# A change to a kernel

A Trainium2 kernel in raw Bass. Each change is traced through the code before it is run; then its result is given, and at the end why.

## The inputs

From the reference program:

~~~python
kernel_name = 'mk_conv_attn_hybrid_d2_conv_nchw256_fb07f7'
~~~

The reference program's inputs, by name, type and shape:

~~~text
x: float32 [2, 256, 48, 48]
L0_conv_q_w: float32 [512, 256]
L0_conv_k_w: float32 [512, 256]
L0_conv_v_w: float32 [512, 256]
L0_conv_out_w: float32 [256, 512]
L0_conv_lambda_q1: float32 [8, 32]
L0_conv_lambda_k1: float32 [8, 32]
L0_conv_lambda_q2: float32 [8, 32]
L0_conv_lambda_k2: float32 [8, 32]
L0_conv_rms_scale: float32 [1, 1, 64]
L1_attn_qkv_w: float32 [256, 768]
L1_attn_qkv_b: float32 [768]
L1_attn_o_w: float32 [256, 256]
L1_attn_o_b: float32 [256]
L1_attn_ffn_w1: float32 [256, 1024]
L1_attn_ffn_b1: float32 [1024]
L1_attn_ffn_w2: float32 [1024, 256]
L1_attn_ffn_b2: float32 [256]
L1_attn_rq_w: float32 [256, 256]
L1_attn_rq_b: float32 [256]
L1_attn_rk_w: float32 [256, 256]
L1_attn_rk_b: float32 [256]
L1_attn_rv_w: float32 [256, 256]
L1_attn_rv_b: float32 [256]
L1_attn_ro_w: float32 [256, 256]
L1_attn_ro_b: float32 [256]
L1_attn_cg_w: float32 [512, 256]
L1_attn_cg_b: float32 [256]
L1_attn_ln1_g: float32 [256]
L1_attn_ln1_b: float32 [256]
L1_attn_ln2_g: float32 [256]
L1_attn_ln2_b: float32 [256]
L1_attn_ln3_g: float32 [256]
L1_attn_ln3_b: float32 [256]
L1_ffn_attention_mask: float32 [8, 1, 1, 4096]
L1_ffn_wr: float32 [256, 1]
L1_ffn_br: float32 [1]
L1_ffn_w1: float32 [256, 1024]
L1_ffn_b1: float32 [1024]
L1_ffn_w2: float32 [1024, 256]
L1_ffn_b2: float32 [256]
~~~

## The kernel

This version passes the check below. Parts that the changes do not touch are left out, as marked.

~~~python
import math
from contextlib import ExitStack
import concourse.bass as bass
from concourse import mybir
F32 = mybir.dt.float32
F32R = mybir.dt.float32r
BF16 = mybir.dt.bfloat16
ALU = mybir.AluOpType
ACT = mybir.ActivationFunctionType
AX = mybir.AxisListType
P = 128
B = 2
C = 256
KC = C // P
N = 48 * 48
T = 384
NC = N // T
SUB = T // P
NT = N // P
H0 = 8
HD = 32
VD = 2 * HD
# ... lines 23 to 28 left out
    def __init__(self, eng, sem, base=0):
        self.eng, self.sem, self.base, self.n = eng, sem, base, 0
    def link(self, ins, pad=None):
# ... lines 32 to 36 left out
def tools(nc, ctx, tag):
    def sb(name, shape, dt=F32):
        return ctx.enter_context(nc.sbuf_tensor(f"{tag}_{name}", shape, dt))
    def ps(name, shape):
        return ctx.enter_context(nc.psum_tensor(f"{tag}_{name}", shape, F32))
    used = []
    def sem(name):
        used.append(ctx.enter_context(nc.semaphore(f"{tag}_{name}")))
        return used[-1]
# ... lines 46 to 53 left out
def norm_and_project(nc, x, wqk, wv, gmat, qk_hi, qk_lo, v_rows):
    MQK = 4 * C // P
    QB, VB = 4, 3
    with ExitStack() as ctx:
        sb, ps, sem = tools(nc, ctx, "proj")
# ... lines 59 to 74 left out
        hi = [sb(f"hi{i}", [P, MQK, T], F32R) for i in range(2)]
        lo = [sb(f"lo{i}", [P, MQK, T], F32R) for i in range(2)]
# ... lines 77 to 196 left out
def differential_attention(nc, qk_hi, qk_lo, v_rows, lambdas, ident, fold, o_rows):
    PARTS = 3
# ... lines 199 to 201 left out
    BANKS = 3
    PBUF = 6
    LOADS = 2 * 2 * PARTS + 1
# ... lines 205 to 207 left out
    SCALE = HD ** -0.5
    on_dve = [g for g in range(STEPS) if g % 4 == 3]
    on_pool = [g for g in range(STEPS) if g not in on_dve]
    ND, NPOOL = len(on_dve) - 1, len(on_pool) - 1
    with ExitStack() as ctx:
        sb, ps, sem = tools(nc, ctx, "diff")
        ks = [[sb(f"ks{i}{j}", [ROWS + 1, N], F32R) for j in range(2)] for i in range(2)]
        qs = [[sb(f"qs{i}{j}", [ROWS + 1, N], F32R) for j in range(2)] for i in range(2)]
        vs = [sb(f"vs{i}", [P, NT, 2, VD]) for i in range(2)]
        q_now = sb("q_now", [ROWS, 2, T], F32R)
        probs = [sb(f"probs{i}", [P, 2 * T]) for i in range(PBUF)]
# ... lines 219 to 222 left out
        maxes = sb("maxes", [P, 2 * SUB, NC])
        neg_max = sb("neg_max", [P, 2 * SUB])
        out_sb = sb("out", [P, T])
        recip = sb("recip", [P, T])
        normed = sb("normed", [P, T])
# ... lines 228 to 237 left out
        scores = [ps(f"scores{i}", [P, 512]) for i in range(BANKS)]
        max_ps = [ps(f"max{i}", [P, 512]) for i in range(BANKS)]
        out_ps = ps("out_ps", [P, 512])
        misc = ps("misc", [P, 512])
        s_const, s_ones, s_lam, s_lamexp, s_lamready = (sem(n) for n in (
            "const", "ones", "lam_step", "lam_exp", "lam_ready"))
        s_ld = [sem(f"loaded{i}") for i in range(2)]
        s_vs, s_qnow = sem("values_ready"), sem("q_now_ready")
        s_st, s_exp, s_pv, s_accp, s_accd = (sem(n) for n in (
            "scores_mm", "exp_done", "pv_mm", "sum_pool_done", "sum_dve_done"))
        s_mx, s_red, s_neg, s_rows, s_row = (sem(n) for n in (
            "max_mm", "max_taken", "neg_max_ready", "rows_mm", "rows_placed"))
        s_oev, s_l, s_rec, s_norm, s_comb, s_cout, s_st_o = (sem(n) for n in (
            "out_taken", "sums_mm", "recip_done", "normed_ready", "combined_mm", "combined_taken", "stored"))
# ... lines 252 to 255 left out
        def units_at(g):
            return list(range(sum(per_step[:g]), sum(per_step[:g + 1])))
        with nc.Block() as block:
# ... lines 259 to 285 left out
            def _(pe):
# ... lines 287 to 293 left out
                def score_step(par, q, c, g):
                    if g == 0:
                        pe.wait_ge(s_row, q * 2 + 2)
                    for j in range(2):
                        pe.wait_ge(s_exp, (q * STEPS + g) * 2 + j + 1)
                        pe.matmul(scores[(2 * g + j) % BANKS][:, 0:T], ks[par][j][:, g * P:(g + 1) * P],
                                  qs[par][j][:, bass.ds(c * T, T)], start=True, stop=True).then_inc(s_st, 1)
                def max_unit(par, q1, u):
                    j, s, k = u // (SUB * NC), u // NC % SUB, u % NC
                    if u % (SUB * NC) == 0:
                        pe.wait_ge(s_qnow, q1 * 2 + j + 1)
                    pe.wait_ge(s_red, q1 * UNITS + u + 1)
                    pe.matmul(max_ps[u % BANKS][:, 0:T], q_now[:, j, s * P:(s + 1) * P],
                              ks[par][j][0:ROWS, k * T:(k + 1) * T], start=True, stop=True).then_inc(s_mx, 1)
                def pv_step(par, q, g, n=None):
                    if g == 0 and n is not None:
                        pe.wait_ge(s_vs, n + 1)
                    if g == 0:
                        pe.wait_ge(s_oev, q)
                    pe.wait_ge(s_exp, (q * STEPS + g) * 2 + 2 + BANKS)
                    for j in range(2):
                        mm = pe.matmul(out_ps[64 * j:64 * j + VD, 0:T], vs[par][:, g, j, :],
                                       probs[g % PBUF][:, j * T:(j + 1) * T], start=g == 0, stop=g == STEPS - 1,
                                       tile_position=(0, 64 * j))
                    mm.then_inc(s_pv, 1)
                def rows(q1, first=False):
                    if not first:
                        pe.wait_ge(s_cout, q1 - 1)
                    pe.wait_ge(s_neg, q1 + 1)
                    for j in range(2):
                        for s in range(SUB):
                            mm = pe.matmul(misc[32 * j:32 * j + 1, s * P:(s + 1) * P],
                                           neg_max[:, j * SUB + s:j * SUB + s + 1], ident_sb[:],
                                           start=True, stop=True, tile_position=(0, 32 * j))
                    mm.then_inc(s_rows, 1)
                def sums(q):
                    pe.wait_ge(s_row, q * 2 + 4)
                    pe.wait_ge(s_accp, (q + 2) * NPOOL)
                    pe.wait_ge(s_accd, (q + 2) * ND)
                    for j in range(2):
                        for k, part in enumerate((sum_pool, sum_dve)):
                            mm = pe.matmul(misc[64 * j:64 * j + VD, 0:T], ones[:],
                                           part[:, j * T:(j + 1) * T], start=k == 0, stop=k == 1,
                                           tile_position=(0, 64 * j))
                    mm.then_inc(s_l, 1)
# ... lines 339 to 341 left out
                def slot(par, q, c, next_par, n=None):
                    for g in range(STEPS):
                        units = units_at(g)
# ... lines 345 to 376 left out
            def _(act):
# ... lines 378 to 389 left out
                def take_out(q):
                    act.wait_ge(s_norm, q + 1)
                    act.wait_ge(s_pv, (q + 1) * STEPS + PBUF)
                    act.activation(out_sb[:], out_ps[:, 0:T], ACT.Copy).then_inc(s_oev, 1)
# ... lines 394 to 400 left out
                def slot(par, q, next_par, c1, n_prev, c_prev):
                    for g in range(STEPS):
# ... lines 403 to 408 left out
                        lap = 1 if g >= PBUF else 0
# ... lines 410 to 445 left out
            def _(dve):
# ... lines 447 to 469 left out
                def max_unit(q1, u):
                    dve.wait_ge(s_mx, (q1 + 1) * UNITS + u + 1)
                    dve.tensor_reduce(maxes[:, u // NC:u // NC + 1, u % NC], max_ps[u % BANKS][:, 0:T], AX.X,
                                      ALU.max).then_inc(s_red, 1)
                def negate(q1):
                    dve.wait_ge(s_rows, q1)
                    dve.wait_ge(s_red, q1 * UNITS + UNITS + BANKS)
                    dve.tensor_reduce(neg_max[:], maxes[:], AX.X, ALU.max, negate=True).then_inc(s_neg, 1)
                def add_up(q, g):
# ... lines 479 to 483 left out
                    acc = probs[on_dve[0] % PBUF] if i == 1 else run_dve
                    to = sum_dve if i == ND else run_dve
                    dve.tensor_tensor(to[:], acc[:], probs[g % PBUF][:], ALU.add).then_inc(s_accd, 1)
                def invert(q, s):
                    if s == 0:
                        dve.wait_ge(s_l, q + 1)
                        dve.wait_ge(s_norm, q + 1)
                    dve.reciprocal(recip[:, s * P:(s + 1) * P], misc[:, s * P:(s + 1) * P]).then_inc(s_rec, 1)
                def normalise(q):
                    dve.wait_ge(s_oev, q + 1)
                    dve.wait_ge(s_rec, (q + 1) * SUB)
                    dve.tensor_tensor(normed[:], out_sb[:], recip[:], ALU.mult).then_inc(s_norm, 1)
# ... lines 496 to 531 left out
            def _(pool):
                pool.sem_inc(s_accp, 2 * NPOOL)
                pool.memset(sum_pool[:], 1.0).then_inc(s_ones, 1)
                def slot(q):
                    for i, g in enumerate(on_pool):
                        if i == 0:
                            continue
                        pool.wait_ge(s_exp, (q * STEPS + g) * 2 + 2 + BANKS)
                        pool.wait_ge(s_accp, (q + 1) * NPOOL + i - 1)
                        acc = probs[on_pool[0] % PBUF] if i == 1 else run_pool
                        to = sum_pool if i == NPOOL else run_pool
                        pool.tensor_tensor(to[:], acc[:], probs[g % PBUF][:], ALU.add).then_inc(s_accp, 1)
# ... lines 544 to 547 left out
def head_norm_and_layer1_inputs(nc, a, o_rows, t_rows, a_t, qk_hi, qk_lo, v_rows):
    MO = 2 * C // P
    MQK = 2 * C // P
    with ExitStack() as ctx:
        sb, ps, sem = tools(nc, ctx, "mid")
# ... lines 553 to 575 left out
        hi = [sb(f"hi{i}", [P, MQK, T], F32R) for i in L]
        lo = [sb(f"lo{i}", [P, MQK, T], F32R) for i in L]
# ... lines 578 to 580 left out
        s_ld = [sem(f"loaded{i}") for i in L]
# ... lines 582 to 589 left out
        with nc.Block() as block:
            @block.sync
            def _(sp):
                for i in L:
                    sp.sem_inc(s_st_t[i], 1)
                    sp.sem_inc(s_st_q[i], 1)
                    sp.sem_inc(s_st_v[i], 1)
                for dst, src in ((wo, a["out_w"]), (wqk, a["wqk1"]), (wv, a["wv1"]), (qk_bias, a["qk_bias1"]),
                                 (to_heads, a["to_heads"]), (from_heads, a["from_heads"]),
                                 (mean_mat, a["mean_mat"]), (gain, a["rms_scale"])):
                    sp.dma_start(dst[:], src).then_inc(s_w, 16)
                sp.dma_start(v_bias[:], a["v_bias1"].partition_broadcast(P)).then_inc(s_w, 16)
                with sp.Fori(0, NC) as c:
                    cols = bass.ds(c * T, T)
                    for i in L:
                        sp.wait_ge(s_t, nth(c, i))
                        for h in range(2):
                            sp.dma_start(o_in[i][h * VD:(h + 1) * VD, :, :],
                                         o_rows[:, bass.ds(1 + i * H0 + h, MO, step=2), cols]
                                         ).then_inc(s_ld[i], 16)
                        sp.dma_start(x_in[i][:], a["x"][i].rearrange("(k p) n -> p k n", p=P)[:, :, cols]
                                     ).then_inc(s_ld[i], 16)
# ... lines 612 to 617 left out
                    for i in L:
                        sp.wait_ge(s_lo, nth(c, i) * MQK)
                        sp.dma_start(qk_hi[i].rearrange("(m p) n -> p m n", p=P)[:, :, cols],
                                     hi[i][:].bitcast(F32)).then_inc(s_st_q[i], 16)
                        sp.dma_start(qk_lo[i].rearrange("(m p) n -> p m n", p=P)[:, :, cols],
                                     lo[i][:].bitcast(F32)).then_inc(s_st_q[i], 16)
# ... lines 624 to 632 left out
            def _(pe):
# ... lines 634 to 682 left out
            def _(act):
                act.wait_ge(s_eps, 1)
                act.wait_ge(s_w, 16 * 9)
                with act.Fori(0, NC) as c:
                    for i in L:
                        act.wait_ge(s_ld[i], (c + 1) * 48)
# ... lines 689 to 699 left out
                    for i in L:
                        act.wait_ge(s_st_q[i], c * 32 + 1)
                        for m in range(MQK):
                            act.wait_ge(s_qk, nth(c, i) * MQK - (MQK - 1) + m)
                            act.activation(hi[i][:, m, :], bank[i][m][:, 0:T], ACT.Identity,
                                           bias=qk_bias[:, m:m + 1]).then_inc(s_hi, 1)
            @block.vector
            def _(dve):
                dve.sem_inc(s_t, B)
                dve.sem_inc(s_vout, B)
                dve.memset(eps[:], LN_EPS).then_inc(s_eps, 1)
                dve.wait_ge(s_w, 16 * 9)
                dve.tensor_scalar(gain[:], gain[:], 1.0 - LAMBDA_INIT, None, ALU.mult).then_inc(s_gain, 1)
                dve.wait_ge(s_gain, 1)
                with dve.Fori(0, NC) as c:
                    for i in L:
                        dve.wait_ge(s_hstd, nth(c, i))
                        dve.reciprocal(h_rstd[i][:], h_std[i][:]).then_inc(s_hrstd, 1)
                    for i in L:
                        dve.wait_ge(s_bc, nth(c, i))
                        for m in range(MO):
                            ins = dve.scalar_tensor_tensor(out=o_norm[i][:, m, :], in0=o_in[i][:, m, :],
                                                           scalar=gain[:, 0:1], in1=bank[i][m][:, 0:T],
                                                           op0=ALU.mult, op1=ALU.mult)
                        ins.then_inc(s_onorm, 1)
                    for i in L:
                        dve.wait_ge(s_y, nth(c, i))
                        dve.wait_ge(s_st_t[i], c * 32 + 1)
                        for k in range(KC):
                            ins = dve.tensor_tensor(t[i][:, k, :], x_in[i][:, k, :], bank[i][k][:, 0:T], ALU.add)
# ... lines 730 to 733 left out
                            ins = dve.tensor_tensor(dev[i][:, k, :], t[i][:, k, :], bank[i][2][:, 0:T], ALU.subtract)
                        ins.then_inc(s_dev, 1)
                    for i in L:
                        dve.wait_ge(s_std, nth(c, i))
                        dve.reciprocal(rstd[i][:], std[i][:]).then_inc(s_rstd, 1)
                        dve.wait_ge(s_rstd, nth(c, i))
                        for k in range(KC):
                            ins = dve.tensor_tensor(ln[i][:, k, :], dev[i][:, k, :], rstd[i][:], ALU.mult)
                        ins.then_inc(s_ln, 1)
                    for i in L:
                        for m in range(MQK):
                            dve.wait_ge(s_hi, nth(c, i) * MQK - (MQK - 1) + m)
                            dve.scalar_tensor_tensor(out=lo[i][:, m, :], in0=bank[i][m][:, 0:T],
                                                     scalar=qk_bias[:, m:m + 1], in1=hi[i][:, m, :].bitcast(F32),
                                                     op0=ALU.add, op1=ALU.subtract).then_inc(s_lo, 1)
                    for i in L:
                        dve.wait_ge(s_v, nth(c, i))
                        dve.wait_ge(s_st_v[i], c * 16 + 1)
                        for s in range(SUB):
                            ins = dve.tensor_tensor(v_out[i][:, s, :], bank[i][s][:, 0:C], v_bias[:], ALU.add)
                        ins.then_inc(s_vout, 1)
# ... lines 755 to 786 stand in the diff
        normed = [sb(f"normed{i}", [P, T]) for i in range(2)]
        ones = sb("ones", [P, DH])
        ident_sb = sb("ident", [P, P])
# ... lines 790 to 801 stand in the diff
        s_oev, s_l, s_rec, s_norm = (sem(n) for n in ("out_taken", "sums_mm", "recip_done", "normed_ready"))
        s_store = [sem(f"stored{i}") for i in range(2)]
        with nc.Block() as block:
            @block.sync
            def _(sp):
# ... lines 807 to 839 stand in the diff
                pe.sem_inc(s_rows, 1)
# ... lines 841 to 996 stand in the diff
                for s in range(SUB):
                    ins = pool.affine_select(out=mask_q[:, s, :], in_=mask_q[:, s, :], compare_op=ALU.is_ge,
                                             fill=MASKED, base=s * P, pattern=[[-1, T]], channel_multiplier=1)
                ins.then_inc(s_mask, 1)
                for s in range(SUB):
# ... lines 1002 to 1016 stand in the diff
    LNS = 3
    WEIGHTS = 24
    with ExitStack() as ctx:
        sb, ps, sem = tools(nc, ctx, "rec")
        L = range(B)
        w = {n: sb(n, [P, KC, C]) for n in ("o_w", "rq_w", "rk_w", "rv_w", "ro_w")}
        w["cg_w"] = sb("cg_w", [P, 2 * KC, C])
        w["ffn_w1"] = sb("ffn_w1", [P, KC, 4 * C])
        w["ffn_w2"] = sb("ffn_w2", [P, FF, C])
        cols = {n: sb(n, [P, KC]) for n in ("o_b", "rq_b", "rk_b", "ro_b", "cg_b", "ffn_b2", "ln1_g", "ln1_b",
                                            "ln2_g", "ln2_b", "ln3_g", "ln3_b")}
        cols["ffn_b1"] = sb("ffn_b1", [P, FF])
        rv_bias = sb("rv_bias", [P, C])
        mean_mat = sb("mean_mat", [P, P])
        ident = sb("ident", [P, P])
        half_cg_b = sb("half_cg_b", [P, KC])
        eps = sb("eps", [P, 1])
        tri = sb("tri", [P, 2 * T])
        gain = [cols["ln1_g"], cols["ln2_g"], cols["ln3_g"]]
        bias = [cols["ln1_b"], cols["ln2_b"], cols["ln3_b"]]
# ... lines 1037 to 1039 left out
        res, par, dev, sq, nm, dn, seq, mrg, t2 = (per_lane(n, [P, KC, T]) for n in (
            "res", "par", "dev", "sq", "nm", "dn", "seq", "mrg", "t2"))
# ... lines 1042 to 1046 left out
        at = [[sb(f"at{i}{k}", [P, 2 * T]) for k in range(2)] for i in L]
        state = per_lane("state", [P, KC, P])
        bank = [[ps(f"bank{i}{k}", [P, 512]) for k in range(4)] for i in L]
        s_w, s_set = sem("weights"), sem("set_up")
        s_ld = [sem(f"loaded{i}") for i in L]
        s_st = [sem(f"stored{i}") for i in L]
# ... lines 1053 to 1057 left out
        (s_a, s_at, s_oe, s_upd, s_num, s_den, s_state, s_rden, s_rec, s_ro, s_gate, s_th, s_diff, s_gated, s_mrg,
# ... lines 1059 to 1067 left out
        def project(pe, to, weight, src, tiles, m):
            for k in range(tiles):
                mm = pe.matmul(to[:, 0:T], weight[:, k, m * P:(m + 1) * P], src(k), start=k == 0, stop=k == tiles - 1)
            return mm
        with nc.Block() as block:
            @block.sync
            def _(sp):
                for i in L:
                    sp.sem_inc(s_st[i], 1)
                loads = [(w[n], a[n]) for n in w] + [(cols[n], a[n]) for n in cols] + [
                    (mean_mat, a["mean_mat"]), (ident, a["ident"])]
                assert len(loads) + 1 == WEIGHTS
                for dst, src in loads:
                    sp.dma_start(dst[:], src).then_inc(s_w, 16)
                sp.dma_start(rv_bias[:], a["rv_b"].partition_broadcast(P)).then_inc(s_w, 16)
                with sp.Fori(0, NC) as c:
                    at_c = bass.ds(c * T, T)
                    for i in L:
                        sp.wait_ge(s_t2, nth(c, i))
                        for dst, src in ((o, o_t), (x, a_t), (t, t_t)):
                            sp.dma_start(dst[i][:], src[i].rearrange("(k p) n -> p k n", p=P)[:, :, at_c]
                                         ).then_inc(s_ld[i], 16)
                    for i in L:
                        sp.wait_ge(s_t2, nth(c + 1, i))
                        sp.dma_start(t2_t[i].rearrange("(k p) n -> p k n", p=P)[:, :, at_c], t2[i][:]
                                     ).then_inc(s_st[i], 16)
                for i in L:
                    sp.wait_ge(s_st[i], NC * 16 + 1)
            @block.tensor
            def _(pe):
# ... lines 1098 to 1113 left out
                with pe.Fori(0, NC) as c:
                    for i in L:
                        pe.wait_ge(s_ld[i], (c + 1) * 48)
# ... lines 1117 to 1143 left out
                    for h in range(HN):
                        half, base = h // 2, DH * (h % 2)
                        rows = slice(base, base + DH)
# ... lines 1147 to 1174 left out
                    for i in L:
                        pe.wait_ge(s_rec, nth(c, i))
# ... lines 1177 to 1202 left out
            def _(act):
                act.wait_ge(s_w, 16 * WEIGHTS)
                act.wait_ge(s_set, 6)
                act.sem_inc(s_num, B)
                act.activation(half_cg_b[:], cols["cg_b"][:], ACT.Copy, scale=0.5).then_inc(s_cgb, 1)
# ... lines 1208 to 1259 left out
            def _(dve):
# ... lines 1261 to 1354 left out
            def _(pool):
# ... lines 1356 to 1360 left out
def routed_ffn(nc, a, t_t, logits, base_t, delta_t):
    FF = 4 * C // P
    WEIGHTS = 7
    with ExitStack() as ctx:
        sb, ps, sem = tools(nc, ctx, "ffn")
# ... lines 1366 to 1378 left out
        row = [sb(f"row{i}", [1, T]) for i in L]
        bank = [[ps(f"bank{i}{k}", [P, 512]) for k in range(4)] for i in L]
        s_w, s_set = sem("weights"), sem("set_up")
        s_ld = [sem(f"loaded{i}") for i in L]
        s_st = [sem(f"stored{i}") for i in L]
        (s_mean, s_dev, s_sq, s_var, s_std, s_rstd, s_x, s_logit, s_row, s_base, s_h, s_gelu, s_f, s_delta) = (
            sem(n) for n in ("mean_mm", "dev_ready", "dev_squared", "var_mm", "std_ready", "rstd_ready", "x_ready",
                             "logit_mm", "row_ready", "base_ready", "hidden_mm", "hidden_ready", "ffn_mm",
                             "delta_ready"))
        with nc.Block() as block:
            @block.sync
            def _(sp):
# ... lines 1391 to 1414 left out
            def _(pe):
# ... lines 1416 to 1454 left out
            def _(act):
# ... lines 1456 to 1482 left out
            def _(dve):
# ... lines 1484 to 1504 left out
def select_and_merge(nc, logits, factors, ident, base_t, delta_t, out):
    KEPT = N // 2 - 1
    with ExitStack() as ctx:
        sb, ps, sem = tools(nc, ctx, "pick")
        L = range(B)
        row = [sb(f"row{i}", [P, N]) for i in L]
# ... lines 1511 to 1517 left out
        before = sb("before", [P, P])
# ... lines 1519 to 1527 left out
        s_ld, s_in = [sem(f"loaded{i}") for i in L], [sem(f"tokens_loaded{i}") for i in L]
# ... lines 1529 to 1612 left out
    qk_hi = nc.dram_tensor("qk_hi", (B, 4 * C, N), F32).ap()
    qk_lo = nc.dram_tensor("qk_lo", (B, 4 * C, N), F32).ap()
    v_rows = nc.dram_tensor("v_rows", (B * N, 2 * C), F32).ap()
# ... lines 1616 to 1690 left out
~~~

## The check

Each version is built for the chip and then run in the instruction-level simulator with its race detector on. The run must end, and the outputs must be finite and agree with the reference within bounds. A version can fail by a data race, a semaphore race, a deadlock, NaN or inf, wrong values, a read of memory that it has not written, or a refusal by the build. The simulator fills memory that was never written with NaN and refuses most reads of bytes that still belong to an earlier tile.

## Change 1, to the kernel above

~~~diff
--- before.py
+++ after.py
@@ -755,32 +755,61 @@
 def causal_attention(nc, qk_hi, qk_lo, v_rows, ident, o_t):
     HN, DH = 4, C // 4
     PAIRS = HN // 2
+    BANKS = 3
     PBUF = 6
-    LOADS = 2 * 6 + 1
+    KV_LOADS, Q_LOADS = 7, 6
     SCALE = DH ** -0.5
     MASKED = -3e38
-    steps = [SUB * (c + 1) for c in range(NC)]
-    first = [sum(steps[:c]) for c in range(NC + 1)]
-    units = [[(j, s, list(range(k, min(k + 2, c + 1)))) for j in range(2) for s in range(SUB)
-              for k in range(0, c + 1, 2)] for c in range(NC)]
-    ufirst = [sum(len(u) for u in units[:c]) for c in range(NC + 1)]
-    adds = [n - 1 for n in steps]
-    afirst = [sum(adds[:c]) for c in range(NC + 1)]
-    at_step = [(c, g) for c in range(NC) for g in range(steps[c])]
-    def units_at(c, g):
-        n = len(units[c + 1])
-        return [u for u in range(n) if u * steps[c] // n == g]
+    assert B == 2 and PAIRS == 2
+    SLOTS = PAIRS * NC
+    steps = [SUB * (z % NC + 1) for z in range(SLOTS)]
+    first = [sum(steps[:z]) for z in range(SLOTS + 1)]
+    at_step = [(z, g) for z in range(SLOTS) for g in range(steps[z])]
+    LAP = first[SLOTS]
+    units = [[(j, s, k) for j in range(2) for s in range(SUB) for k in range(z % NC + 1)] for z in range(SLOTS)]
+    ufirst = [sum(len(u) for u in units[:z]) for z in range(SLOTS + 1)]
+    ULAP = ufirst[SLOTS]
+    afirst = [sum(n - 1 for n in steps[:z]) for z in range(SLOTS + 1)]
+    ALAP = afirst[SLOTS]
+    PIECES = (0, 2), (2, NC)
+    plan = [([], [], []) for _ in range(LAP)]
+    pair_steps, ahead = first[NC], len(units[0]) + len(units[1])
+    for z in range(SLOTS):
+        par, c = divmod(z, NC)
+        n = ufirst[NC] - ahead
+        for u in range(len(units[z])):
+            k = ufirst[z] - par * ufirst[NC] + u
+            if c < 2:
+                at = (par - 1) * pair_steps + first[NC - 1] + k * (steps[NC - 1] - 2) // ahead
+            else:
+                at = par * pair_steps + (k - ahead) * (first[NC - 1] - 1) // n
+            lap = 1 if at < 0 else 0
+            plan[at % LAP][0].append((lap, z, u))
+        plan[at % LAP][1].append((lap, z))
+        plan[(at + 1) % LAP][2].append((lap, z))
+        assert at + 1 < first[z]
+    def sums_step(z):
+        return min(2, z % NC * 2)
+    def thirds_at(z, g):
+        s = g - sums_step(z) - 1
+        last = steps[z] - sums_step(z) - 2
+        return [k for k in range(SUB) if min(k, last) == s]
+    sums_at = [first[z] + sums_step(z) for z in range(1, SLOTS)] + [LAP]
+    def rows_before(z):
+        return sum(len(plan[at][2]) for at in range(min(sums_at[z] + 1, LAP)))
+    def sums_before(at):
+        return sum(1 for x in sums_at if x < at)
     with ExitStack() as ctx:
         sb, ps, sem = tools(nc, ctx, "causal")
-        ka = [sb(f"ka{j}", [P, N], F32R) for j in range(2)]
-        kb = [sb(f"kb{j}", [DH + 1, N], F32R) for j in range(2)]
+        ka = [[sb(f"ka{i}{j}", [P, N], F32R) for j in range(2)] for i in range(2)]
+        kb = [[sb(f"kb{i}{j}", [DH + 1, N], F32R) for j in range(2)] for i in range(2)]
         qa = [sb(f"qa{j}", [P, N], F32R) for j in range(2)]
         qb = [sb(f"qb{j}", [DH + 1, N], F32R) for j in range(2)]
-        vs = sb("vs", [P, NT, 2, DH])
+        vs = [sb(f"vs{i}", [P, NT, 2, DH]) for i in range(2)]
         probs = [sb(f"probs{i}", [P, 2 * T]) for i in range(PBUF)]
         run_sum = sb("run_sum", [P, 2 * T])
         row_sum = sb("row_sum", [P, 2 * T])
-        maxes = sb("maxes", [P, 2 * SUB, 3])
+        maxes = [sb(f"maxes{i}", [P, 2 * SUB, NC]) for i in range(2)]
         neg_max = sb("neg_max", [P, 2 * SUB])
         out_sb = sb("out", [P, T])
         recip = sb("recip", [P, T])
@@ -790,12 +819,13 @@
         ident_bf = sb("ident_bf", [P, P], BF16)
         mask_q = sb("mask_q", [P, SUB, T], BF16)
         mask_k = sb("mask_k", [P, SUB, T], BF16)
-        scores = [ps(f"scores{i}", [P, 2, 512]) for i in range(2)]
-        max_ps = ps("max", [P, 2, 512])
+        scores = [ps(f"scores{i}", [P, 512]) for i in range(BANKS)]
+        max_ps = [ps(f"max{i}", [P, 512]) for i in range(BANKS)]
         out_ps = ps("out_ps", [P, 512])
         misc = ps("misc", [P, 512])
         s_const, s_ones, s_zero, s_mask = sem("const"), sem("ones"), sem("mask_zeroed"), sem("masks_ready")
-        s_ld = [sem(f"loaded{c}") for c in range(NC)]
+        s_kv = [[sem(f"keys_loaded{i}{k}") for k in range(2)] for i in range(2)]
+        s_q = [sem(f"queries_loaded{c}") for c in range(NC)]
         s_st, s_exp, s_pv, s_acc = (sem(n) for n in ("scores_mm", "exp_done", "pv_mm", "row_sum_done"))
         s_mx, s_red, s_neg, s_rows, s_row = (sem(n) for n in (
             "max_mm", "max_taken", "neg_max_ready", "rows_mm", "rows_placed"))
@@ -807,33 +837,59 @@
                 for i in range(2):
                     sp.sem_inc(s_store[i], 1)
                 sp.dma_start(ident_sb[:], ident).then_inc(s_const, 16)
-                parts = qk_hi, qk_lo
-                hi, lo = (x.rearrange("b (x h j d) n -> (b x h) j d n", x=2, h=PAIRS, j=2) for x in parts)
+                hi, lo = (x.rearrange("b (x h j d) n -> (b x h) j d n", x=2, h=PAIRS, j=2)
+                          for x in (qk_hi, qk_lo))
+                def load_queries(b, par, c):
+                    cols = slice(c * T, (c + 1) * T)
+                    for j in range(2):
+                        for dst, row, src in ((qa, 0, hi), (qa, DH, hi), (qb, 0, lo)):
+                            sp.dma_start(dst[j][row:row + DH, cols].bitcast(F32),
+                                         src[bass.ds(b * 2 * PAIRS + par, 1), j, :, cols].rearrange(
+                                             "a d n -> (a d) n")).then_inc(s_q[c], 16)
+                def load_keys(b, par, piece):
+                    start, end = PIECES[piece]
+                    cols = slice(start * T, end * T)
+                    for j in range(2):
+                        for dst, row, src in ((ka, 0, hi), (ka, DH, lo), (kb, 0, hi)):
+                            sp.dma_start(dst[par][j][row:row + DH, cols].bitcast(F32),
+                                         src[bass.ds(b * 2 * PAIRS + PAIRS + par, 1), j, :, cols].rearrange(
+                                             "a d n -> (a d) n")).then_inc(s_kv[par][piece], 16)
+                    sp.dma_start(vs[par][:, start * SUB:end * SUB, :, :].rearrange("p t j d -> p t (j d)"),
+                                 v_rows.rearrange("b (t p) c -> p (b t) c", p=P)[
+                                     :, bass.ds(b * NT + start * SUB, (end - start) * SUB),
+                                     par * 2 * DH:(par + 1) * 2 * DH]).then_inc(s_kv[par][piece], 16)
+                def store(b, z):
+                    par, c = divmod(z, NC)
+                    sp.wait_ge(s_norm, b * SLOTS + z + 2)
+                    sp.dma_start(o_t.rearrange("b (h p) n -> p (b h) n", p=P)[
+                        :, bass.ds(b * PAIRS + par, 1), c * T:(c + 1) * T].rearrange("p a n -> p (a n)"),
+                        normed[z % 2][:]).then_inc(s_store[z % 2], 16)
+                for c in range(2):
+                    load_queries(0, 0, c)
+                load_keys(0, 0, 0)
+                load_keys(0, 0, 1)
+                for c in range(2, NC):
+                    load_queries(0, 0, c)
                 with sp.Fori(0, B) as b:
-                    with sp.Fori(0, PAIRS) as h:
-                        it = b * PAIRS + h
-                        sp.wait_ge(s_pv, it * first[NC] + PBUF)
+                    for par in range(PAIRS):
+                        nb, npar = (b, 1) if par == 0 else (B - 1 - b, 0)
+                        sp.wait_ge(s_pv, b * LAP + first[par * NC] + PBUF)
+                        for piece in range(2):
+                            load_keys(nb, npar, piece)
                         for c in range(NC):
-                            cols = slice(c * T, (c + 1) * T)
-                            for j in range(2):
-                                q = [x[bass.ds(b * 2 * PAIRS + h, 1), j, :, cols].rearrange("a d n -> (a d) n")
-                                     for x in (hi, lo)]
-                                k = [x[bass.ds(b * 2 * PAIRS + PAIRS + h, 1), j, :, cols].rearrange("a d n -> (a d) n")
-                                     for x in (hi, lo)]
-                                for dst, row, src in ((ka, 0, k[0]), (ka, DH, k[1]), (kb, 0, k[0]),
-                                                      (qa, 0, q[0]), (qa, DH, q[0]), (qb, 0, q[1])):
-                                    sp.dma_start(dst[j][row:row + DH, cols].bitcast(F32), src).then_inc(s_ld[c], 16)
-                            sp.dma_start(vs[:, c * SUB:(c + 1) * SUB, :, :].rearrange("p t j d -> p t (j d)"),
-                                         v_rows.rearrange("b (t p) c -> p (b t) c", p=P)[
-                                             :, bass.ds(b * NT + c * SUB, SUB), bass.ds(h * 2 * DH, 2 * DH)]
-                                         ).then_inc(s_ld[c], 16)
-                        for c in range(NC):
-                            sp.wait_ge(s_norm, it * NC + c + 2)
-                            sp.dma_start(o_t.rearrange("b (h p) n -> p (b h) n", p=P)[
-                                :, bass.ds(it, 1), c * T:(c + 1) * T].rearrange("p a n -> p (a n)"),
-                                normed[c % 2][:]).then_inc(s_store[c % 2], 16)
+                            z = par * NC + c
+                            sp.wait_ge(s_pv, b * LAP + first[z + 1] + PBUF)
+                            load_queries(nb, npar, c)
+                            if c > 0:
+                                store(b, z - 1)
+                        store(b, par * NC + NC - 1)
                 for i in range(2):
-                    sp.wait_ge(s_store[i], B * PAIRS * NC // 2 * 16 + 1)
+                    sp.wait_ge(s_store[i], B * SLOTS // 2 * 16 + 1)
+                for piece in range(2):
+                    sp.wait_ge(s_kv[0][piece], (B + 1) * KV_LOADS * 16)
+                    sp.wait_ge(s_kv[1][piece], B * KV_LOADS * 16)
+                for c in range(NC):
+                    sp.wait_ge(s_q[c], (B * PAIRS + 1) * Q_LOADS * 16)
             @block.tensor
             def _(pe):
                 pe.sem_inc(s_pv, PBUF)
@@ -841,156 +897,179 @@
                 pe.wait_ge(s_const, 16)
                 pe.wait_ge(s_ones, 2)
                 pe.wait_ge(s_mask, 3)
-                def score_step(it, c, g):
+                def score_step(b, z, g):
+                    par, c = divmod(z, NC)
                     if g == 0:
-                        pe.wait_ge(s_row, (it * NC + c + 1) * 2)
-                    pe.wait_ge(s_exp, it * first[NC] + max(first[c] + g + 1, 2))
+                        pe.wait_ge(s_row, (b * SLOTS + z + 1) * 2 + 1)
                     cols, keys = slice(c * T, (c + 1) * T), slice(g * P, (g + 1) * P)
                     diagonal = g - SUB * c
                     for j in range(2):
-                        to = scores[(first[c] + g) % 2][:, j, 0:T]
-                        pe.matmul(to, ka[j][:, keys], qa[j][:, cols], start=True, stop=False)
-                        mm = pe.matmul(to, kb[j][:, keys], qb[j][:, cols], start=False, stop=diagonal < 0)
+                        at = (first[z] + g) * 2 + j
+                        pe.wait_ge(s_exp, b * 2 * LAP + at + 1)
+                        to = scores[at % BANKS][:, 0:T]
+                        pe.matmul(to, ka[par][j][:, keys], qa[j][:, cols], start=True, stop=False)
+                        mm = pe.matmul(to, kb[par][j][:, keys], qb[j][:, cols], start=False, stop=diagonal < 0)
                         if diagonal >= 0:
                             mm = pe.matmul(to, ident_bf[:], mask_k[:, diagonal, :], start=False, stop=True)
-                    mm.then_inc(s_st, 1)
-                def max_unit(it, c, u):
+                        mm.then_inc(s_st, 1)
+                def max_unit(b, z, u):
+                    par, c = divmod(z, NC)
                     if u == 0:
-                        pe.wait_ge(s_ld[c], (it + 1) * LOADS * 16)
-                    pe.wait_ge(s_red, it * ufirst[NC] + ufirst[c] + u + 1)
-                    j, s, chunks = units[c][u]
+                        pe.wait_ge(s_q[c], (b * PAIRS + par + 1) * Q_LOADS * 16)
+                        pe.wait_ge(s_kv[par][0 if c < PIECES[0][1] else 1], (b + 1) * KV_LOADS * 16)
+                    j, s, k = units[z][u]
+                    at = ufirst[z] + u
+                    pe.wait_ge(s_red, b * ULAP + at + 1)
                     queries = slice(c * T + s * P, c * T + (s + 1) * P)
-                    for k, at in enumerate(chunks):
-                        to, keys = max_ps[:, k, 0:T], slice(at * T, (at + 1) * T)
-                        pe.matmul(to, qa[j][:, queries], ka[j][:, keys], start=True, stop=False)
-                        mm = pe.matmul(to, qb[j][0:DH, queries], kb[j][0:DH, keys], start=False, stop=at < c)
-                        if at == c:
-                            mm = pe.matmul(to, ident_bf[:], mask_q[:, s, :], start=False, stop=True)
+                    to, keys = max_ps[at % BANKS][:, 0:T], slice(k * T, (k + 1) * T)
+                    pe.matmul(to, qa[j][:, queries], ka[par][j][:, keys], start=True, stop=False)
+                    mm = pe.matmul(to, qb[j][0:DH, queries], kb[par][j][0:DH, keys], start=False, stop=k < c)
+                    if k == c:
+                        mm = pe.matmul(to, ident_bf[:], mask_q[:, s, :], start=False, stop=True)
                     mm.then_inc(s_mx, 1)
-                def pv_step(it, c, g):
+                def pv_step(b, z, g):
                     if g == 0:
-                        pe.wait_ge(s_oev, it * NC + c + 1)
-                    pe.wait_ge(s_exp, it * first[NC] + first[c] + g + 3)
+                        pe.wait_ge(s_oev, b * SLOTS + z + 1)
+                    pe.wait_ge(s_exp, (b * LAP + first[z] + g) * 2 + 2 + BANKS)
                     for j in range(2):
-                        mm = pe.matmul(out_ps[DH * j:DH * (j + 1), 0:T], vs[:, g, j, :],
-                                       probs[(first[c] + g) % PBUF][:, j * T:(j + 1) * T],
-                                       start=g == 0, stop=g == steps[c] - 1, tile_position=(0, DH * j))
+                        mm = pe.matmul(out_ps[DH * j:DH * (j + 1), 0:T], vs[z // NC][:, g, j, :],
+                                       probs[(first[z] + g) % PBUF][:, j * T:(j + 1) * T],
+                                       start=g == 0, stop=g == steps[z] - 1, tile_position=(0, DH * j))
                     mm.then_inc(s_pv, 1)
-                def rows(it, c):
-                    pe.wait_ge(s_rec, it * NC + max(c - 1, 0) + 1)
-                    pe.wait_ge(s_neg, it * NC + c + 1)
+                def rows(b, z, sums_done):
+                    pe.wait_ge(s_rec, sums_done * SUB + SUB)
+                    pe.wait_ge(s_row, (b * SLOTS + z) * 2 + 1)
+                    pe.wait_ge(s_neg, b * SLOTS + z + 1)
                     for j in range(2):
                         for s in range(SUB):
                             mm = pe.matmul(misc[32 * j:32 * j + 1, s * P:(s + 1) * P],
                                            neg_max[:, j * SUB + s:j * SUB + s + 1], ident_sb[:],
                                            start=True, stop=True, tile_position=(0, 32 * j))
                     mm.then_inc(s_rows, 1)
-                def sums(it, c):
-                    if c < NC - 1:
-                        pe.wait_ge(s_row, (it * NC + c + 2) * 2)
-                    else:
-                        pe.wait_ge(s_rec, it * NC + c + 1)
-                    pe.wait_ge(s_acc, it * afirst[NC] + afirst[c + 1] + 1)
+                def sums(b, z):
+                    pe.wait_ge(s_row, (b * SLOTS + 2 + rows_before(z)) * 2 + 1)
+                    pe.wait_ge(s_rec, (b * SLOTS + z) * SUB + SUB)
+                    pe.wait_ge(s_acc, (b + 1) * ALAP + afirst[z + 1])
                     for j in range(2):
                         mm = pe.matmul(misc[DH * j:DH * (j + 1), 0:T], ones[:], row_sum[:, j * T:(j + 1) * T],
                                        start=True, stop=True, tile_position=(0, DH * j))
                     mm.then_inc(s_l, 1)
-                with pe.Fori(0, B * PAIRS) as it:
-                    for u in range(len(units[0])):
-                        max_unit(it, 0, u)
-                    rows(it, 0)
-                    for c in range(NC):
-                        for g in range(steps[c]):
-                            score_step(it, c, g)
-                            if c + 1 < NC:
-                                for u in units_at(c, g):
-                                    max_unit(it, c + 1, u)
-                            if g > 0:
-                                pv_step(it, c, g - 1)
-                            if c > 0 and g == 2:
-                                sums(it, c - 1)
-                        pv_step(it, c, steps[c] - 1)
-                        if c + 1 < NC:
-                            rows(it, c + 1)
-                    sums(it, NC - 1)
+                for z in range(2):
+                    for u in range(len(units[z])):
+                        max_unit(0, z, u)
+                    rows(0, z, 0)
+                with pe.Fori(0, B) as b:
+                    for at, (z, g) in enumerate(at_step):
+                        todo, _, made = plan[at]
+                        n = 1 if len(todo) > 2 else 0
+                        for lap, uz, u in todo[:n]:
+                            max_unit(b + lap, uz, u)
+                        score_step(b, z, g)
+                        for lap, uz, u in todo[n:n + 1]:
+                            max_unit(b + lap, uz, u)
+                        if g > 0:
+                            pv_step(b, z, g - 1)
+                        for lap, uz, u in todo[n + 1:]:
+                            max_unit(b + lap, uz, u)
+                        for lap, rz in made:
+                            rows(b + lap, rz, b * SLOTS + sums_before(at))
+                        if z > 0 and g == sums_step(z):
+                            sums(b, z - 1)
+                        if g == steps[z] - 1:
+                            pv_step(b, z, g)
+                    sums(b, SLOTS - 1)
             @block.scalar
             def _(act):
-                act.sem_inc(s_exp, 2)
+                act.sem_inc(s_exp, BANKS)
                 act.sem_inc(s_oev, 1)
-                def place_row(it, c):
-                    act.wait_ge(s_rows, it * NC + c + 2)
+                act.sem_inc(s_row, 1)
+                def place_row(b, z):
+                    c = z % NC
+                    act.wait_ge(s_rows, b * SLOTS + z + 2)
                     act.activation(qb[1][DH:DH + 1, c * T:(c + 1) * T], misc[32:33, 0:T], ACT.Copy).then_inc(s_row, 1)
-                with act.Fori(0, B * PAIRS) as it:
-                    place_row(it, 0)
-                    for c in range(NC):
-                        for g in range(steps[c]):
-                            at = first[c] + g
-                            act.wait_ge(s_st, it * first[NC] + at + 1)
-                            act.wait_ge(s_pv, it * first[NC] + max(at + 1, PBUF))
-                            if at >= PBUF:
-                                bc, bg = at_step[at - PBUF]
-                                act.wait_ge(s_acc, it * afirst[NC] + afirst[bc] + max(bg, 1) + 1)
-                            elif at == 0:
-                                act.wait_ge(s_acc, it * afirst[NC] + 1)
-                            act.activation(probs[at % PBUF][:].rearrange("p (j n) -> p j n", j=2),
-                                           scores[at % 2][:, :, 0:T], ACT.Exp, scale=SCALE).then_inc(s_exp, 1)
-                        act.wait_ge(s_norm, it * NC + c + 1)
-                        act.wait_ge(s_pv, it * first[NC] + first[c + 1] + PBUF)
-                        act.activation(out_sb[:], out_ps[:, 0:T], ACT.Copy).then_inc(s_oev, 1)
-                        if c + 1 < NC:
-                            place_row(it, c + 1)
+                def take_out(b, z):
+                    act.wait_ge(s_norm, b * SLOTS + z + 1)
+                    act.wait_ge(s_pv, b * LAP + first[z + 1] + PBUF)
+                    act.activation(out_sb[:], out_ps[:, 0:T], ACT.Copy).then_inc(s_oev, 1)
+                for z in range(2):
+                    place_row(0, z)
+                with act.Fori(0, B) as b:
+                    for at, (z, g) in enumerate(at_step):
+                        act.wait_ge(s_pv, b * LAP + at + 1)
+                        bz, bg = at_step[at - PBUF]
+                        act.wait_ge(s_acc, (b + (1 if at >= PBUF else 0)) * ALAP + afirst[bz] + max(bg, 1))
+                        for j in range(2):
+                            act.wait_ge(s_st, (b * LAP + at) * 2 + j + 1)
+                            act.activation(probs[at % PBUF][:, j * T:(j + 1) * T],
+                                           scores[(2 * at + j) % BANKS][:, 0:T], ACT.Exp, scale=SCALE
+                                           ).then_inc(s_exp, 1)
+                        if g == 0 and z > 0:
+                            take_out(b, z - 1)
+                        for lap, rz in plan[at][2]:
+                            place_row(b + lap, rz)
+                    take_out(b, SLOTS - 1)
             @block.vector
             def _(dve):
-                dve.sem_inc(s_red, 1)
-                dve.sem_inc(s_rec, 1)
+                dve.sem_inc(s_red, BANKS)
+                dve.sem_inc(s_rec, SUB)
                 dve.sem_inc(s_norm, 1)
-                for j in range(2):
-                    ins = dve.memset(kb[j][DH:DH + 1, :].bitcast(F32), 1.0)
+                for par in range(2):
+                    for j in range(2):
+                        ins = dve.memset(kb[par][j][DH:DH + 1, :].bitcast(F32), 1.0)
                 ins.then_inc(s_ones, 1)
                 dve.memset(ones[:], 1.0).then_inc(s_ones, 1)
                 dve.wait_ge(s_const, 16)
                 dve.tensor_copy(ident_bf[:], ident_sb[:]).then_inc(s_mask, 1)
-                def max_unit(it, c, u):
-                    j, s, chunks = units[c][u]
-                    dve.wait_ge(s_mx, it * ufirst[NC] + ufirst[c] + u + 1)
-                    k = chunks[0] // 2
-                    dve.tensor_reduce(maxes[:, j * SUB + s:j * SUB + s + 1, k], max_ps[:, 0:len(chunks), 0:T],
-                                      AX.XY, ALU.max).then_inc(s_red, 1)
-                def negate(it, c):
-                    dve.wait_ge(s_rows, it * NC + c + 1)
-                    dve.wait_ge(s_red, it * ufirst[NC] + ufirst[c + 1] + 1)
-                    dve.tensor_reduce(neg_max[:], maxes[:, :, 0:c // 2 + 1], AX.X, ALU.max,
+                def max_unit(b, z, u):
+                    j, s, k = units[z][u]
+                    at = ufirst[z] + u
+                    dve.wait_ge(s_mx, b * ULAP + at + 1)
+                    dve.tensor_reduce(maxes[z % 2][:, j * SUB + s:j * SUB + s + 1, k], max_ps[at % BANKS][:, 0:T],
+                                      AX.X, ALU.max).then_inc(s_red, 1)
+                def negate(b, z):
+                    dve.wait_ge(s_rows, b * SLOTS + z + 1)
+                    dve.wait_ge(s_red, b * ULAP + ufirst[z + 1] + BANKS)
+                    dve.tensor_reduce(neg_max[:], maxes[z % 2][:, :, 0:z % NC + 1], AX.X, ALU.max,
                                       negate=True).then_inc(s_neg, 1)
-                def place_row(it, c):
-                    dve.wait_ge(s_rows, it * NC + c + 2)
+                def place_row(b, z):
+                    c = z % NC
+                    dve.wait_ge(s_rows, b * SLOTS + z + 2)
                     dve.tensor_copy(qb[0][DH:DH + 1, c * T:(c + 1) * T], misc[0:1, 0:T]).then_inc(s_row, 1)
-                def normalise(it, c):
-                    dve.wait_ge(s_l, it * NC + c + 1)
-                    dve.wait_ge(s_norm, it * NC + c + 1)
-                    dve.reciprocal(recip[:], misc[:, 0:T]).then_inc(s_rec, 1)
-                    dve.wait_ge(s_oev, it * NC + c + 2)
-                    dve.wait_ge(s_store[c % 2], (it * (NC // 2) + c // 2) * 16 + 1)
-                    dve.wait_ge(s_rec, it * NC + c + 2)
-                    dve.tensor_tensor(normed[c % 2][:], out_sb[:], recip[:], ALU.mult).then_inc(s_norm, 1)
-                with dve.Fori(0, B * PAIRS) as it:
-                    for u in range(len(units[0])):
-                        max_unit(it, 0, u)
-                    negate(it, 0)
-                    place_row(it, 0)
-                    for c in range(NC):
-                        for g in range(steps[c]):
-                            if c + 1 < NC:
-                                for u in units_at(c, g):
-                                    max_unit(it, c + 1, u)
-                            if c > 0 and g == 2:
-                                normalise(it, c - 1)
-                        if c + 1 < NC:
-                            negate(it, c + 1)
-                            place_row(it, c + 1)
-                    normalise(it, NC - 1)
+                def invert(b, z, s):
+                    if s == 0:
+                        dve.wait_ge(s_l, b * SLOTS + z + 1)
+                        dve.wait_ge(s_norm, b * SLOTS + z + 1)
+                    dve.reciprocal(recip[:, s * P:(s + 1) * P], misc[:, s * P:(s + 1) * P]).then_inc(s_rec, 1)
+                def normalise(b, z):
+                    dve.wait_ge(s_oev, b * SLOTS + z + 2)
+                    dve.wait_ge(s_store[z % 2], (b * (SLOTS // 2) + z // 2) * 16 + 1)
+                    dve.wait_ge(s_rec, (b * SLOTS + z + 1) * SUB + SUB)
+                    dve.tensor_tensor(normed[z % 2][:], out_sb[:], recip[:], ALU.mult).then_inc(s_norm, 1)
+                for z in range(2):
+                    for u in range(len(units[z])):
+                        max_unit(0, z, u)
+                    negate(0, z)
+                    place_row(0, z)
+                with dve.Fori(0, B) as b:
+                    for at, (z, g) in enumerate(at_step):
+                        todo, complete, made = plan[at]
+                        for lap, uz, u in todo:
+                            max_unit(b + lap, uz, u)
+                        for lap, cz in complete:
+                            negate(b + lap, cz)
+                        for lap, rz in made:
+                            place_row(b + lap, rz)
+                        if z > 0:
+                            for s in thirds_at(z, g):
+                                invert(b, z - 1, s)
+                            if SUB - 1 in thirds_at(z, g):
+                                normalise(b, z - 1)
+                    for s in range(SUB):
+                        invert(b, SLOTS - 1, s)
+                    normalise(b, SLOTS - 1)
             @block.gpsimd
             def _(pool):
-                pool.sem_inc(s_acc, 1)
+                pool.sem_inc(s_acc, ALAP)
                 pool.memset(mask_q[:], 0.0).then_inc(s_zero, 1)
                 pool.memset(mask_k[:], 0.0).then_inc(s_zero, 1)
                 pool.wait_ge(s_zero, 2)
@@ -1002,15 +1081,15 @@
                     ins = pool.affine_select(out=mask_k[:, s, :], in_=mask_k[:, s, :], compare_op=ALU.is_ge,
                                              fill=MASKED, base=-s * P, pattern=[[1, T]], channel_multiplier=-1)
                 ins.then_inc(s_mask, 1)
-                with pool.Fori(0, B * PAIRS) as it:
-                    for c in range(NC):
-                        for g in range(1, steps[c]):
-                            at = first[c] + g
-                            pool.wait_ge(s_exp, it * first[NC] + at + 3)
-                            pool.wait_ge(s_acc, it * afirst[NC] + afirst[c] + g)
-                            acc = probs[(at - 1) % PBUF] if g == 1 else run_sum
-                            to = row_sum if g == steps[c] - 1 else run_sum
-                            pool.tensor_tensor(to[:], acc[:], probs[at % PBUF][:], ALU.add).then_inc(s_acc, 1)
+                with pool.Fori(0, B) as b:
+                    for at, (z, g) in enumerate(at_step):
+                        if g == 0:
+                            continue
+                        pool.wait_ge(s_exp, (b * LAP + at) * 2 + 2 + BANKS)
+                        pool.wait_ge(s_acc, (b + 1) * ALAP + afirst[z] + g - 1)
+                        acc = probs[(at - 1) % PBUF] if g == 1 else run_sum
+                        to = row_sum if g == steps[z] - 1 else run_sum
+                        pool.tensor_tensor(to[:], acc[:], probs[at % PBUF][:], ALU.add).then_inc(s_acc, 1)
 def recurrence_gate_and_ffn(nc, a, o_t, a_t, t_t, t2_t):
     HN, DH = 4, C // 4
     FF = 4 * C // P
~~~

### Trace

1. Hunks in order.
 - Constants: `BANKS`, `SLOTS`, `steps`, `units`, `plan`, `sums_step`, `thirds_at`, `sums_at`, `rows_before`, `sums_before`. They schedule max units, negates, rows and sums.
 - SBUF: `ka`, `kb`, `vs`, `maxes` become pairs.
 - PSUM: `scores` and `max_ps` become three single banks each; `out_ps` and `misc` stay.
 - Semaphores: `s_ld` is replaced by `s_kv[par][piece]` and `s_q[c]`.
 - sync: loads split into queries, key pieces and stores, with a loop over `b` and an unrolled pair.
 - tensor: `score_step`, `max_unit`, `pv_step`, `rows`, `sums` are recounted and follow `plan`.
 - scalar: one exp per `j`, plus `take_out` and `place_row`.
 - vector: `max_unit`, `negate`, `place_row`, reciprocals in thirds, `normalise`.
 - gpsimd: the running sum is recounted with `ALAP`.

2. Numbers. NC = 6, SUB = 3, SLOTS = 12. `steps` is 3, 6, 9, 12, 15, 18 twice; `first` is 0, 3, 9, 18, 30, 45, 63, 66, 72, 81, 93, 108, 126, so LAP = 126. Units per slot are 6, 12, 18, 24, 30, 36 twice; ULAP = 252. Adds per pair are 57, so ALAP = 114. `ahead` = 18 and `n` = 108.

3. Space. `ka`, `kb`, `qa`, `qb` take 12 × 9216 = 110592 bytes per partition, `vs` 18432, `probs` 18432, `run_sum` and `row_sum` 6144, the rest about 12 KB. The total is near 162 KiB, while the Trainium skill gives about 208 KiB usable. PSUM is 3 + 3 + 1 + 1 = 8 banks, exactly the eight that exist. This closes.

4. Does the unit order match the counters? Slots 2 to 5 get steps 0 to 43, slots 6 and 7 steps 45 to 60, slots 8 to 11 steps 63 to 106, and the next lap's slots 0 and 1 steps 108 to 123. That is rising `ufirst` order after the 18 units before the loop. With `s_red` started at 3, unit k waits for k + 1, which means unit k - 3 has been reduced, the previous user of bank k % 3; 252 divides by 3. The max banks are safe.

5. Do the loads suffice? `s_kv[0]` gets 1 + 2 loads per piece and `s_kv[1]` gets 2; each `s_q[c]` gets 1 + 4. The last prefetch, `max_unit(2, 0, u)`, waits for `(4 + 0 + 1) * 96` on `s_q[0]` and `3 * 112` on `s_kv[0][0]`. Both are reached. New keys for a pair wait on `s_pv` for the end of that pair's previous use.

6. Exp and sum counters. The score wait `b * 2 * LAP + at + 1` with a start of 3 frees the bank used three accesses earlier. For `at` < 6 in lap 0, `at_step[at - 6]` is slot 11 with g = 12 to 17, so the wait is at most 97 + 17 = 114, met by `pool.sem_inc(s_acc, ALAP)`. Slot 0 can start.

7. `s_row` has two incrementers. `rows(z)` waits for `(b * SLOTS + z) * 2 + 1`, both engines' earlier rows, so neither engine can run a row ahead to satisfy the count for the other. `rows(0)` needs 1, which only `act.sem_inc(s_row, 1)` can give at that point. No ambiguity.

8. `misc` is shared by `rows`, `sums` and the reciprocals. When are rows made? For slot 2, k runs 18 to 35 and the last at is 17 * 44 // 108 = 6. So `negate` of slot 2 is at step 6, and its row is made at step 7. Likewise rows are made at 17, 29, 44 (slots 3 to 5), 50, 61 (slots 6, 7), 70, 80, 92, 107 (slots 8 to 11), and 113, 124 (next slots 0, 1).

9. When are sums and thirds? `sums_at` is 5, 11, 20, 32, 47, 63, 68, 74, 83, 95, 110, 126. For slot 1, `sums_step` = 2 and `last` = 6 - 2 - 2 = 2, so `thirds_at` gives third 0 at g = 3, third 1 at g = 4, third 2 at g = 5. Those are steps 6, 7 and 8 for the reciprocals of slot 0.

10. Can a row be made between a sum and its last third? Step 7 lies after the sum at 5 and before the third at 8. On the tensor queue at step 7, `rows(b + lap, rz, b * SLOTS + sums_before(at))` with b = 0 has `sums_before(7)` = 1. Its line `pe.wait_ge(s_rec, sums_done * SUB + SUB)` therefore waits for 6.

11. What has `s_rec` reached? `dve.sem_inc(s_rec, SUB)` gives 3. The vector stream at step 6 runs its units, `negate(0, 2)`, then `invert(0, 0, 0)`, giving 4. At step 7 it runs its units, then `place_row(0, 2)`, and only afterwards `invert(0, 0, 1)`; `invert(0, 0, 2)` follows at step 8.

12. Does `place_row(0, 2)` pass without the tensor row? It waits `dve.wait_ge(s_rows, b * SLOTS + z + 2)` = 4. `s_rows` is 1 from the start plus 2 from `rows(0, 0, 0)` and `rows(0, 1, 0)`, that is 3. The fourth increment is `rows(0, 2, 1)` itself, on the tensor queue, which is held at `s_rec` >= 6. The vector stream cannot reach the two reciprocals that would raise 4 to 6.

13. Could anything else break the cycle? `s_rec` is incremented only by the initial `sem_inc` and by `invert`, both on the vector stream; `s_rows` only by the initial increment and `rows`, both on the tensor stream. The vector units at step 7 come before `place_row` and the tensor units at step 7 before `rows`, so neither alters the cycle. The vector instructions follow the stream's program order; the Trainium skill describes that engine's queue as strict FIFO. No timing gets past this.

14. Is step 7 reached? Before it stand the sum at step 5, needing `s_row` >= 5 (rows 0 and 1 placed), `s_rec` >= 3, and `s_acc` >= 116 (114 plus two adds of slot 0). All are available. `invert(0, 0, 0)` needs `s_l` >= 1 and `s_norm` >= 1, both met. So the streams do arrive.

15. Other places with the same shape: the sum at 47 has thirds at 48, 49, 50, and the row at 50 is placed before the third at 50; the sum at 68 with the row at 70; the sum at 110 with the row at 113. The first is already final.

16. Does another failure come earlier? `neg_max` is guarded by `s_rows` in `negate`, and `maxes` alternates by `z % 2`, with units of slot z + 2 issued after `rows(z)` has waited on `s_neg`. The ones rows of `kb` are set before `s_ones` reaches 2, and `vs` arrives under `s_kv`. In lap 0 up to step 7 no unordered access was found, and no operand breaks a stated rule. The forecast is a hang: tensor waits on `s_rec` 6 with 4 present, vector waits on `s_rows` 4 with 3 present, certain on every schedule.

Verdict before the run: it deadlocks (chance of passing: 3 in 100).

### Result

The version deadlocked.

~~~text
DeadlockException: Deadlock detected!
simulate(): machine quiescent with 9 timeline(s) still parked — deadlock:
  Core 0: PE waits for DVE, DVE waits for PE.
  The program has branches, so an instruction said to be still to come may never run.
  Core 0: PE is stuck at I-8692 (EventSemaphore, just before kernel.py:945): causal_recip_done (Sem199) is 4 and must be >= 6. DVE I-14861 (Reciprocal, kernel.py:1042) adds 1 on each pass of its loop, and DVE is stuck in that loop at I-14873; 35 more instructions would add to it.
  Core 0: DVE is stuck at I-14873 (TensorCopy, kernel.py:1037): causal_rows_mm (Sem195) is 3 and must be >= 4. PE I-8701 (Matmult, kernel.py:945) would add 1, but comes 7 instructions after I-8692, where PE is stuck; 11 more instructions would add to it.
  Core 0: PL is stuck at I-16189 (RegisterAlu, just before kernel.py:1092): causal_exp_done (Sem189) is 19 and must be >= 21. ACT I-12628 (Activation, kernel.py:1003) adds 1 on each pass of its loop, and ACT is stuck in that loop at I-12759; 251 more instructions would add to it.
  Core 0: ACT is stuck at I-12759 (Activation, kernel.py:989): causal_rows_mm (Sem195) is 3 and must be >= 4. PE I-8701 (Matmult, kernel.py:945) would add 1, but comes 7 instructions after 
~~~

## Trying a fix

Steps 10 to 12 found it: PE holds causal_recip_done at 4 against 6, DVE holds causal_rows_mm at 3 against 4. The repair must put every third of the last sum before the row, at steps 7, 50, 70 and 113 alike; `last` and the vector order do that.

~~~diff
--- before.py
+++ after.py
@@ -793,5 +793,5 @@
     def thirds_at(z, g):
         s = g - sums_step(z) - 1
-        last = steps[z] - sums_step(z) - 2
+        last = steps[z] - sums_step(z) - 3
         return [k for k in range(SUB) if min(k, last) == s]
     sums_at = [first[z] + sums_step(z) for z in range(1, SLOTS)] + [LAP]
@@ -1058,6 +1058,4 @@
                         for lap, cz in complete:
                             negate(b + lap, cz)
-                        for lap, rz in made:
-                            place_row(b + lap, rz)
                         if z > 0:
                             for s in thirds_at(z, g):
@@ -1065,4 +1063,6 @@
                             if SUB - 1 in thirds_at(z, g):
                                 normalise(b, z - 1)
+                        for lap, rz in made:
+                            place_row(b + lap, rz)
                     for s in range(SUB):
                         invert(b, SLOTS - 1, s)
~~~

The thirds now end at steps 7 and 70 in six-step slots, at 64 in slot 6, and stay at 50 and 113. Each precedes `place_row` of its step, so `rows` can pass. The new risk is `normalise` before `place_row`, but its `s_oev` and `s_store` counts come from earlier steps. Semaphore totals and space are unchanged. A race or wrong value that the hang hid remains possible. Chance of passing: 88 in 100.

The patched version passed the check.

The run confirms that both streams now pass steps 7, 50, 70 and 113 with correct outputs; no chip ran it. The patch cures the cycle, and by the code needs both edits, the new `last` and the `place_row` loop moved behind the thirds, though neither was run alone. It gives up some spreading: two thirds share a step at 7 and 70. Slot 6's thirds all fall at 64, which no row required. No further place shows the slip.

## Why change 1 failed

Two in-order streams must not each wait for what the other issues only after its own wait. The rule comes from the code. Before the change, one reciprocal per sum ran in `normalise(it, c - 1)` at `g == 2`, and `place_row` followed only at the slot's end.

A chip should hang too (not run): only these streams raise the two semaphores, and the Trainium skill's PSUM page calls VectorE's queue strict FIFO.

The trace in hindsight. The forecast of a hang was right. Steps 10 to 12 decided it and hold. Recounting confirms the rows at 7, 50, 70 and 113, the sums at 5, 47, 68 and 110, and LAP = 126. The result settles that the streams reach step 7, as step 14 argued: the stalled Pool wait, 19 against 21, agrees with eight finished exp steps, 3 + 16. Step 15's further places were not reached by the failing run; the patched version went through them and passed. No deciding step rested on left-out lines.

To carry over. When a schedule splits a buffer's drain over several steps of an in-order stream, check at each step whether a placement waiting on another engine precedes a drain piece which that engine awaits. Compare the semaphore counts at the steps where the two plans meet.
